# A change to a kernel

A Trainium2 kernel in Tile. Each change is traced through the code before it is run; then its result is given, and at the end why.

## The inputs

From the reference program:

~~~python
kernel_name = 'mk_sandwich_d1_jaxref_r4_e464f4'
def setup_inputs(seed: int=0):
    np.random.seed(seed)
    _w = jnp.asarray
    def _L0_attn_setup():
        import jax, jax.numpy as jnp
        import numpy as np
        EPS = 1e-06
        N_HEADS = 16
        def _stable_softmax(x):
            x_max = jax.lax.stop_gradient(jnp.max(x, axis=-1, keepdims=True))
            exp_x = jnp.exp(jnp.clip(x - x_max, -50.0, 50.0))
            return exp_x / (jnp.sum(exp_x, axis=-1, keepdims=True) + EPS)
        key = jax.random.key(seed)
        k1, k2, k3 = jax.random.split(key, 3)
        B, S, D = (2, 512, 256)
        x = jax.random.normal(k1, (B, S, D), dtype=jnp.float32)
        Wqkv = jax.random.normal(k2, (3 * D, D), dtype=jnp.float32) * 0.02
        Wout = jax.random.normal(k3, (D, D), dtype=jnp.float32) * (0.02 / np.sqrt(2))
        return {'x': x, 'Wqkv': Wqkv, 'Wout': Wout}
    _L0_attn_in = _L0_attn_setup()
    def _L0_ffn_setup():
        import jax, jax.numpy as jnp
        import numpy as np
        D_IN, D_HID = (256, 1024)
        def _ternary(key, shape):
            return jax.random.randint(key, shape, -1, 2).astype(jnp.float32)
        def _tlin(x, w, s):
            return jnp.einsum('bsi,oi->bso', x, w) * s
        key = jax.random.key(seed)
        ks = jax.random.split(key, 12)
        inv = lambda fan: 1.0 / np.sqrt(fan).astype(np.float32)
        return {'x': jax.random.normal(ks[0], (4, 512, D_IN), dtype=jnp.float32), 'w1_w': _ternary(ks[1], (D_HID, D_IN)), 'w1_s': jax.random.uniform(ks[2], (D_HID,), dtype=jnp.float32) * inv(D_IN), 'w2_w': _ternary(ks[3], (D_HID, D_IN)), 'w2_s': jax.random.uniform(ks[4], (D_HID,), dtype=jnp.float32) * inv(D_IN), 'h1_w': _ternary(ks[5], (D_HID, D_HID)), 'h1_s': jax.random.uniform(ks[6], (D_HID,), dtype=jnp.float32) * inv(D_HID), 'h2_w': _ternary(ks[7], (D_HID, D_HID)), 'h2_s': jax.random.uniform(ks[8], (D_HID,), dtype=jnp.float32) * inv(D_HID), 'w3_w': _ternary(ks[9], (D_IN, D_HID)), 'w3_s': jax.random.uniform(ks[10], (D_IN,), dtype=jnp.float32) * inv(D_HID)}
    _L0_ffn_in = _L0_ffn_setup()
    _d = {'L0_attn_x': _L0_attn_in['x'], 'L0_attn_Wqkv': _L0_attn_in['Wqkv'], 'L0_attn_Wout': _L0_attn_in['Wout'], 'L0_ffn_w1_w': _L0_ffn_in['w1_w'], 'L0_ffn_w1_s': _L0_ffn_in['w1_s'], 'L0_ffn_w2_w': _L0_ffn_in['w2_w'], 'L0_ffn_w2_s': _L0_ffn_in['w2_s'], 'L0_ffn_h1_w': _L0_ffn_in['h1_w'], 'L0_ffn_h1_s': _L0_ffn_in['h1_s'], 'L0_ffn_h2_w': _L0_ffn_in['h2_w'], 'L0_ffn_h2_s': _L0_ffn_in['h2_s'], 'L0_ffn_w3_w': _L0_ffn_in['w3_w'], 'L0_ffn_w3_s': _L0_ffn_in['w3_s']}
    _x0 = _d['L0_attn_x']
    _d['L0_attn_x'] = jax.random.normal(jax.random.fold_in(jax.random.key(seed), 1), (4, 1024, 256), dtype=_x0.dtype)
    del _x0
    return _d
~~~

## The kernel

This version passes the check below. Parts that the changes do not touch are left out, as marked.

~~~python
import math
from contextlib import ExitStack
import concourse.bass as bass
import concourse.tile as tile
from concourse import mybir
from concourse.masks import make_identity
from concourse._compat import with_exitstack
F32 = mybir.dt.float32
F32R = mybir.dt.float32r
BF16 = mybir.dt.bfloat16
I32 = mybir.dt.int32
AF = mybir.ActivationFunctionType
ALU = mybir.AluOpType
AX = mybir.AxisListType
PSUM = bass.MemoryType.PSUM
P = 128
HEADS = 16
DH = 16
SLOT = 32
HPG = P // SLOT
NG = HEADS // HPG
PARTS = 4
ROWS = PARTS * DH
RING = 8
# ... lines 25 to 31 left out
NQ = 512
TPQ = NQ // P
@with_exitstack
def tile_attention_ffn_block(ctx: ExitStack, tc: tile.TileContext, x, wqk, wv, wo, w1, w1s, w2, w2s, h1, h1s, h2, h2s, w3, w3s, out):
    nc = tc.nc
    B, S, D = x.shape
    bad = ctx.enter_context(tc.tile_pool(name="flag", bufs=1)).tile([1, 1], I32, name="bad")
    tile_fast(tc, x, wqk, wv, wo, w1, w1s, w2, w2s, h1, h1s, h2, h2s, w3, w3s, out, bad)
    failed = nc.values_load(bad[0:1, 0:1], min_val=0, max_val=1 << 24)
    with tc.If(failed > 0):
        tile_general(tc, x, wqk, wv, wo, w1, w1s, w2, w2s, h1, h1s, h2, h2s, w3, w3s, out)
class Step:
    def __init__(self, run, gap=0, tensor=True):
        self.run, self.gap, self.tensor = run, gap, tensor
class Norms:
    def __init__(self, nc, const, small):
        self.nc, self.small = nc, small
        self.minus_half = const.tile([P, TPQ], F32, name="minus_half")
        nc.vector.memset(self.minus_half, -0.5)
    def gather(self, tiles, i0=0, mv=None):
        nc = self.nc
        if mv is None:
            mv = self.small.tile([P, TPQ, 2], F32, tag="mv", name="mv")
        for i, t in enumerate(tiles):
            st = self.small.tile([P, 6], F32, tag="st", name="st")
            nc.vector.bn_stats(st, t)
            nc.vector.bn_aggr(mv[:, i0 + i, :], st)
        return mv
    def root(self, mv, n=TPQ):
        nc = self.nc
        ve = self.small.tile([P, TPQ], F32, tag="ve", name="ve")
        nc.vector.tensor_scalar(ve[:, :n], mv[:, :n, 1], LN_EPS, None, ALU.add)
        rstd = self.small.tile([P, TPQ], F32, tag="rstd", name="rstd")
        nc.gpsimd.tensor_tensor(rstd[:, :n], ve[:, :n], self.minus_half[:, :n], ALU.pow)
        return mv, rstd
    def stats(self, tiles):
        return self.root(self.gather(tiles), len(tiles))
    def apply(self, o, t, stats, i):
        mv, rstd = stats
        self.nc.vector.tensor_scalar(o, t, mv[:, i, 0:1], rstd[:, i : i + 1], ALU.subtract, ALU.mult)
@with_exitstack
def tile_fast(ctx: ExitStack, tc: tile.TileContext, x, wqk, wv, wo, w1, w1s, w2, w2s, h1, h1s, h2, h2s, w3, w3s, out, bad):
    nc = tc.nc
    B, S, D = x.shape
    HID = w1.shape[1]
    DC = D // P
    HC = HID // P
    NT = S // P
    NH = S // NQ
    HPT = P // DH
    GPT = HPT // HPG
    const = ctx.enter_context(tc.tile_pool(name="const", bufs=1))
    xpool = ctx.enter_context(tc.tile_pool(name="x", bufs=1))
    small = ctx.enter_context(tc.tile_pool(name="small", bufs=3))
    dram = ctx.enter_context(tc.tile_pool(name="rounded", bufs=1, space=bass.MemoryType.DRAM))
    xs = [xpool.tile([P, NT, D], F32, tag=f"x{b}", name=f"x{b}") for b in range(B)]
    assert EARLY == NH * P
    def pieces(h, view):
        t, n = NH + (TPQ - 1) * h, TPQ * h
        return (slice(n, n + 1), view[:, h : h + 1, :]), (slice(n + 1, n + TPQ), view[:, t : t + TPQ - 1, :])
    def load_x(b):
        view = x[b].rearrange("(t p) d -> p t d", p=P)
        for h in range(NH):
            for at, tokens in pieces(h, view):
                nc.sync.dma_start(out=xs[b][:, at, :], in_=tokens)
    load_x(0)
    ident = const.tile([P, P], F32, name="ident")
    make_identity(nc, ident)
    ones = const.tile([P, 1], F32, name="ones")
# ... lines 101 to 107 stand in the diff
    rounded = {n: dram.tile(list(w.shape), F32R, name=f"{n}_r") for n, w in weights.items()}
    scales = {}
    for name, w in (("w1", w1s), ("w2", w2s), ("h1", h1s), ("h2", h2s)):
        scales[name] = const.tile([P, HC], F32, name=f"{name}_scale")
# ... lines 112 to 123 stand in the diff
                nc.gpsimd.tensor_copy(wqk_sb[:, c], slotted[:, c, :, :, 0:DH])
        nc.scalar.dma_start(out=wv_sb, in_=wv.rearrange("(c p) d -> p c d", p=P))
        def load_wo(c):
            for h in range(HPT):
                r = SLOT * (HPT * c + h)
# ... lines 129 to 154 stand in the diff
            k = blocks.index((n, c, j))
            width = min(NQ, weights[n].shape[1])
            st = {}
            def load():
                st["w"] = work.tile([P, NQ], F32, tag="w", name="w", bufs=1)
                nc.gpsimd.dma_start(out=st["w"][:, :width], in_=weights[n][c * P : (c + 1) * P, j : j + width])
            def cast():
                st["r"] = work.tile([P, NQ], F32R, tag="wr", name="wr", bufs=1)
                nc.gpsimd.tensor_copy(st["r"][:, :width], st["w"][:, :width])
            def count():
                w, r = st["w"][:, :width], st["r"][:, :width]
                nc.vector.scalar_tensor_tensor(w, w, 1.0, r.bitcast(F32), ALU.mult, ALU.not_equal, accum_out=misses[:, k : k + 1])
                nc.gpsimd.dma_start(out=rounded[n][c * P : (c + 1) * P, j : j + width].bitcast(F32), in_=r.bitcast(F32))
            return [Step(load, 0, False), Step(cast, 2, False), Step(count, 1, False)]
        def to_scalar(o, i, scale=1.0):
            nc.scalar.activation(o, i, AF.Copy, scale=scale)
        def to_vector(o, i, scale=1.0):
            nc.vector.tensor_scalar(o, i, scale, None, ALU.mult)
        def prologue(b, space, copy):
            st = {}
            def rows(h):
                return [xs[b][:, t, :] for t in range(h * TPQ, (h + 1) * TPQ)]
            def gather(h, i):
                def run():
                    if h == i == 0:
                        st["xT"] = work.tile([P, DC, S], F32, tag="xT", name=f"xT_{b}", bufs=1)
                    st["mv", h] = norms.gather(rows(h)[i : i + 2], i, st.get(("mv", h)))
                return run
            def root(h):
                def run():
                    st["ln", h] = norms.root(st["mv", h])
                return run
            def apply(h, i0):
                def run():
                    if i0 == 0:
                        st["xn"] = work.tile([P, TPQ, D], F32, tag="xn", name="xn", bufs=1)
                    for i in range(i0, i0 + 2):
                        norms.apply(st["xn"][:, i, :], rows(h)[i], st["ln", h], i)
                return run
            def transposes(h, c):
                def run():
                    pt = space(f"pt_{b}_{h}_{c}")
                    for i in range(TPQ):
                        nc.tensor.transpose(pt[:, i * P : (i + 1) * P], st["xn"][:, i, c * P : (c + 1) * P], ident)
                    copy(st["xT"][:, c, h * NQ : (h + 1) * NQ], pt)
                return run
            def values(t0):
                def run():
                    pv = space(f"pv_{b}_{t0}").rearrange("p (t d) -> p t d", d=D)
                    for i in range(2):
                        for c in range(DC):
                            nc.tensor.matmul(pv[:, i, :], st["xT"][:, c, (t0 + i) * P : (t0 + i + 1) * P], wv_sb[:, c, :], start=c == 0, stop=c == DC - 1)
                    copy(cv[:, t0 : t0 + 2, :], pv)
                return run
            def project(w, m, h):
                def run():
                    pp = space(f"p{w}_{b}_{m}_{h}")
                    for c in range(DC):
                        nc.tensor.matmul(pp, wqk_sb[:, c, w, HPT * m : HPT * (m + 1), :], st["xT"][:, c, h * NQ : (h + 1) * NQ], start=c == 0, stop=c == DC - 1)
                    hi, lo = (cq[w, m, k][:, h * NQ : (h + 1) * NQ] for k in ("hi", "lo"))
                    scale = 1.0 if w else 1.0 / math.sqrt(DH)
                    copy(hi, pp, scale)
                    nc.vector.scalar_tensor_tensor(lo, pp, scale, hi.bitcast(F32), ALU.mult, ALU.subtract)
                return run
            kinds = [(w, m) for w in range(2) for m in range(DC)]
            def squares(w, m, h):
                def run():
                    sq = st["sq", w, m] = work.tile([P, NQ], BF16, tag="sq", name="sq", bufs=4)
                    hi = cq[w, m, "hi"][:, h * NQ : (h + 1) * NQ].bitcast(F32)
                    nc.gpsimd.tensor_tensor(sq, hi, hi, ALU.mult)
                return run
            def total(m):
                def run():
                    if m == 0:
                        st["norm"] = work.tile([P, NT], F32, tag="norm", name=f"norm_{b}", bufs=1)
                        st["sum"] = work.tile([P, DC], F32, tag="sum", name="sum", bufs=1)
                        st["sum2"] = work.tile([P, DC], BF16, tag="sum2", name="sum2", bufs=1)
                    t = st["sum"][:, m : m + 1]
                    nc.vector.tensor_reduce(t, cq[1, m, "hi"].bitcast(F32), AX.X, ALU.add)
                    nc.gpsimd.tensor_tensor(st["sum2"][:, m : m + 1], t, t, ALU.mult)
                return run
            def bound(h):
                def run():
                    pn = space(f"pn_{b}_{h}")
                    for k, (w, m) in enumerate(kinds):
                        nc.tensor.matmul(pn[SLOT * k : SLOT * (k + 1), :], heads_bf, st["sq", w, m], start=True, stop=True)
                    nc.vector.tensor_reduce(st["norm"][:, TPQ * h : TPQ * (h + 1)], pn.rearrange("p (t n) -> p t n", n=P), AX.X, ALU.max)
# ... lines 242 to 268 left out
            qk = [[[Step(project(w, m, h), 1) for w in (1, 0)] for h in range(NH)] for m in range(DC)]
# ... lines 270 to 274 left out
        def copies(g, w, c0=0, c1=S):
            m, i = g // GPT, g % 2
            def copy(u, j, n):
                def run(queue):
                    k = "hi" if (j // 2 == 0 if w == 0 else j % 2 == 0) else "lo"
                    r = (g % GPT) * HPG * DH + (2 * u + n) * DH
                    o = n * ROWS + j * DH
                    queue.dma_start(out=stacks[w, i, u][o : o + DH, c0:c1].bitcast(F32), in_=cq[w, m, k][r : r + DH, c0:c1].bitcast(F32))
                return run
            return [copy(u, j, n) for u in range(2) for j in range(PARTS) for n in range(2)]
        def stack(b, g):
            for w in (1, 0):
                for copy in copies(g, w):
                    copy(nc.sync)
            stacked[g % 2] = b, g
        def slots(b, g, t0=0, t1=NT):
            def run():
                nc.gpsimd.tensor_copy(
                    vaug[g % 2][:, t0:t1, :, 0:DH], cv[:, t0:t1, HPG * DH * g : HPG * DH * (g + 1)].rearrange("p t (h e) -> p t h e", e=DH)
                )
                slotted[g % 2] = b, g, t1
            return run
        stacked, slotted = [None] * 2, [None] * 2
        tiles = [(b, g, h, c, u) for b in range(B) for g in range(NG) for h in range(NH) for c in range(NT) for u in range(2)]
        def pair(k):
            return ring[k // 2 % len(ring)]
        def exponentials(k):
            b, g, h, c, u = tiles[k]
            assert stacked[g % 2] == (b, g)
            s = ps.tile([P, 2, NQ], F32, tag="big", name="s")
            for a in range(2):
                r = slice(ROWS * a, ROWS * (a + 1))
                nc.tensor.matmul(s[:, a, :], stacks[1, g % 2, u][r, c * P : (c + 1) * P], stacks[0, g % 2, u][r, h * NQ : (h + 1) * NQ], start=True, stop=True)
            nc.scalar.activation(pair(k)[:, u], s, AF.Exp)
        def weigh(k, acc):
            b, g, _, c, _ = tiles[k]
# ... lines 311 to 313 left out
        def rise(k):
            b, g, h, c, _ = tiles[k]
            if c == 1:
                tops[b, g, h] = work.tile([P, 2, 2, P], F32, tag="top", name="top")
# ... lines 318 to 320 left out
        def divide(g, h, o, top):
            def run():
                side.borrowed = True
                both = ps.tile([P, 2, NQ], F32, tag="big", name="po")
                po, pm = both[:, 0], both[:, 1].rearrange("p (i k) -> p i k", k=P)
                for i in range(HPG):
                    nc.tensor.transpose(pm[:, i], top[:, i // 2, i % 2], ident)
                for t in range(TPQ):
                    nc.tensor.transpose(po[:, t * P : (t + 1) * P], o[:, t * P : (t + 1) * P], ident)
                em = small.tile([P, HPG], F32, tag="em", name="em")
                nc.vector.tensor_reduce(em, pm, AX.X, ALU.max)
                po = po.rearrange("p (t i s) -> p t i s", t=TPQ, s=SLOT)
                den = small.tile([P, TPQ, HPG], F32, tag="den", name="den")
                nc.vector.scalar_tensor_tensor(den[:, 0], em, SM_EPS, po[:, 0, :, DH], ALU.mult, ALU.add)
                nc.vector.tensor_copy(den[:, 1:], po[:, 1:, :, DH])
                nc.vector.reciprocal(den, den)
                nc.vector.tensor_mul(
                    on[h][:, :, HPG * DH * g : HPG * DH * (g + 1)].rearrange("p t (i e) -> p t i e", e=DH),
                    po[:, :, :, 0:DH], den.unsqueeze(3).to_broadcast([P, TPQ, HPG, DH]),
                )
            return [Step(run, 1)]
        def ending(b, h, copy):
            st = {}
            def transposes(c):
# ... lines 345 to 351 stand in the diff
                    copy(st["oT"][:, c, :], pt)
                return run
            def project(t0):
                def run():
                    py = misc(f"py_{b}_{h}_{t0}").rearrange("p (t d) -> p t d", d=D)
                    for i in range(2):
                        for c in range(DC):
                            nc.tensor.matmul(py[:, i, :], st["oT"][:, c, (t0 + i) * P : (t0 + i + 1) * P], wo_sb[:, c, :], start=c == 0, stop=c == DC - 1)
                    copy(st["y"][:, t0 : t0 + 2, :], py)
                return run
            def gather(i):
                def run():
                    st["mv"] = norms.gather([st["y"][:, j, :] for j in range(i, i + 2)], i, st.get("mv"))
                return run
            def root():
                st["ln"] = norms.root(st["mv"])
            def apply(i0):
                def run():
                    for i in range(i0, i0 + 2):
                        norms.apply(st["y"][:, i, :], st["y"][:, i, :], st["ln"], i)
                return run
            def residual(i):
                def run():
                    xr = xs[b][:, h * TPQ + i : h * TPQ + i + 2, :]
                    nc.vector.tensor_add(xr, xr, st["y"][:, i : i + 2, :])
# ... lines 377 to 382 stand in the diff
        class Side:
            def __init__(self):
                self.first, self.rest, self.slot = [], [], 0
                self.borrowed = False
            def add(self, steps, first=False):
                chain = [list(steps), self.slot]
                (self.first if first else self.rest).append(chain)
                return chain
            def take(self):
                self.slot += 1
                self.borrowed = False
                free = True
                for chain in self.first + self.rest:
                    steps = chain[0]
                    while steps and self.slot - chain[1] >= steps[0].gap and (free or not steps[0].tensor):
                        step = steps.pop(0)
                        chain[1] = self.slot
                        step.run()
                        free = free and not step.tensor
            def flush(self):
                while any(c[0] for c in self.first + self.rest):
                    self.take()
        side = Side()
        accs, tops, ends, later = {}, {}, {}, {}
        def begin(b):
            if b + 1 < B:
                norm, xt, qk, v, flags = prologue(b + 1, misc, to_vector)
                qk1 = sum(qk[1], [])
                qk1[0].gap = 3
# ... lines 412 to 418 stand in the diff
            if g == NG - 1:
                unit[0].extend(ending(b, h, to_vector))
                ends[b, h] = unit
            if h < NH - 1:
                return
# ... lines 424 to 429 stand in the diff
                stack(at, n)
                slots(at, n)()
            if g == NG - 3 and b + 1 < B:
                v, qk1 = later["rest"]
# ... lines 434 to 441 stand in the diff
            for h in range(NH):
                for step in norm[h]:
                    step.run()
            for h in range(NH):
                for step in xt[h]:
                    step.run()
                for w, step in zip((1, 0), qk[0][h]):
                    step.run()
                    for i, copy in enumerate(copies(0, w, h * NQ, (h + 1) * NQ)):
                        copy(queues[i % len(queues)])
            stacked[0] = 0, 0
            for step in v[: len(v) // 2]:
                step.run()
            slots(0, 0, 0, NT // 2)()
            stack(0, 1)
            for c in range(DC):
                load_wo(c)
            side.add(v[len(v) // 2 :] + [Step(slots(0, 0), 0, False), Step(slots(0, 1), 0, False)] + sum(qk[1], []) + [Step(lambda: side.add(flags), 0, False)])
            begin(0)
            side.add([s for k in blocks for s in check_weights(*k)])
            made = seen = weighed = 0
            def make(end):
                nonlocal made
                for k in range(made, min(end, len(tiles))):
                    assert k - weighed < RING
                    exponentials(k)
                    made = k + 1
            while weighed < len(tiles):
                n = made
                make(n + TURN - side.borrowed)
                if made == len(tiles):
                    n = made
                for k in range(seen, n - 1, 2):
                    rise(k)
                    seen += 2
                while weighed + 2 <= n:
                    b, g, h, c, _ = tiles[weighed]
                    if c == 0:
                        accs[b, g, h] = ps_acc.tile([P, NQ], F32, tag="acc", name="acc")
                    weigh(weighed, accs[b, g, h])
                    weighed += 2
                    if c == NT - 1:
                        unit_end(b, g, h)
# ... lines 485 to 580 stand in the diff
    B, S, D = x.shape
    HID = w1.shape[1]
    DC = D // P
    HC = HID // P
    NT = S // P
    NH = S // NQ
    const = ctx.enter_context(tc.tile_pool(name="gconst", bufs=1))
    small = ctx.enter_context(tc.tile_pool(name="gsmall", bufs=3))
    work = ctx.enter_context(tc.tile_pool(name="gwork", bufs=2))
    one = ctx.enter_context(tc.tile_pool(name="gone", bufs=1))
    ps = ctx.enter_context(tc.tile_pool(name="gps", bufs=2, space=PSUM))
    ps_acc = ctx.enter_context(tc.tile_pool(name="gps_acc", bufs=1, space=PSUM))
    ps_misc = ctx.enter_context(tc.tile_pool(name="gps_misc", bufs=2, space=PSUM))
    ident = const.tile([P, P], F32, name="gident")
    make_identity(nc, ident)
    norms = Norms(nc, const, small)
    extra = ident.rearrange("p (i j) -> p i j", j=SLOT)[:, :, DH]
    extra_rows = const.tile([P, 1], F32, name="extra_rows")
    nc.vector.tensor_reduce(extra_rows, extra, AX.X, ALU.add)
    sel_sum = const.tile([P, NG, HEADS], F32, name="sel_sum")
    nc.vector.memset(sel_sum, 0.0)
    for g in range(NG):
        nc.vector.tensor_copy(sel_sum[:, g, HPG * g : HPG * (g + 1)], extra)
    sel_head = const.tile([HEADS, HEADS, SLOT], F32, name="sel_head")
    nc.vector.tensor_copy(sel_head, ident[0:HEADS, 0:HEADS].unsqueeze(2).to_broadcast([HEADS, HEADS, SLOT]))
# ... lines 606 to 610 left out
    wqk_sb = const.tile([P, DC, 2, NG, P], F32, name="gwqk")
    wv_sb = const.tile([P, DC, D], F32, name="gwv")
    wo_sb = const.tile([P, NG, D], F32, name="gwo")
    w3_sb = const.tile([P, HC, D], F32, name="gw3")
    w3s_sb = const.tile([P, D], F32, name="gw3s")
    nc.sync.dma_start(out=wqk_sb, in_=wqk.rearrange("(c p) (k g s) -> p c k g s", p=P, k=2, g=NG))
    nc.sync.dma_start(out=wv_sb, in_=wv.rearrange("(c p) d -> p c d", p=P))
    nc.sync.dma_start(out=wo_sb, in_=wo.rearrange("(g p) d -> p g d", p=P))
    nc.sync.dma_start(out=w3_sb, in_=w3.rearrange("(c p) d -> p c d", p=P))
    nc.sync.dma_start(out=w3s_sb, in_=w3s.partition_broadcast(P))
    scales = {}
    for name, w in (("w1", w1s), ("w2", w2s), ("h1", h1s), ("h2", h2s)):
        scales[name] = const.tile([P, HC], F32, name=f"g{name}_scale")
        nc.sync.dma_start(out=scales[name], in_=w)
    def misc(name):
        return ps_misc.tile([P, NQ], F32, tag="misc", name=name)
    def rows(t, h):
        return [t[:, i, :] for i in range(h * TPQ, (h + 1) * TPQ)]
    def transposed(o, src):
        st = norms.stats(src)
        pts = [misc("gpt") for _ in range(DC)]
        for i, t in enumerate(src):
            xn = work.tile([P, D], F32, tag="xn", name="gxn")
            norms.apply(xn, t, st, i)
            for c, pt in enumerate(pts):
                nc.tensor.transpose(pt[:, i * P : (i + 1) * P], xn[:, c * P : (c + 1) * P], ident)
        for c, pt in enumerate(pts):
            nc.vector.tensor_copy(o[:, c, :], pt)
    def add_normalised(y, r):
        st = norms.stats([y[:, i, :] for i in range(TPQ)])
# ... lines 641 to 647 left out
                s = ps.tile([P, 2, NQ], F32, tag="big", name="gm")
# ... lines 649 to 660 left out
                s = ps.tile([P, 2, NQ], F32, tag="big", name="gs")
# ... lines 662 to 673 left out
    def attention(xb):
# ... lines 675 to 682 left out
        qk = {}
# ... lines 684 to 720 left out
    def feed_forward(xb, h):
# ... lines 722 to 724 left out
        for m in range(HC):
            sg = work.tile([P, NQ], F32, tag="sg", name="gsg")
            nc.scalar.activation(sg, layer(w1, xT, DC, m), AF.Silu, scale=scales["w1"][:, m : m + 1])
            nc.vector.scalar_tensor_tensor(i[:, m, :], layer(w2, xT, DC, m), scales["w2"][:, m : m + 1], sg, ALU.mult, ALU.mult)
# ... lines 729 to 747 left out
def kernel(**inputs):
# ... lines 749 to 752 left out
    B, S, D = a["attn_x"].shape
# ... lines 754 to 778 left out
~~~

## The check

Each version is built for the chip and then run in the instruction-level simulator with its race detector on. The run must end, and the outputs must be finite and agree with the reference within bounds. A version can fail by a data race, a semaphore race, a deadlock, NaN or inf, wrong values, a read of memory that it has not written, or a refusal by the build. The simulator fills memory that was never written with NaN and refuses most reads of bytes that still belong to an earlier tile. Tile gives a tile its slot at its first write; tiles of one tag take their slots in the order in which the code first writes them, while other ready work may be reordered; a deadlock over slots is found when the kernel is built.

## Change 1, to the kernel above

~~~diff
--- before.py
+++ after.py
@@ -101,7 +101,7 @@
     nc.vector.memset(ones, 1.0)
     nc.scalar.activation(small.tile([P, 1], F32, tag="warm", name="warm", bufs=1), ones, AF.Exp)
     norms = Norms(nc, const, small)
-    weights = {"w1": w1, "w2": w2, "h1": h1, "h2": h2, "w3": w3}
+    weights = {"w1": w1, "w2": w2, "w3": w3, "h1": h1, "h2": h2}
     blocks = [(n, c, j) for n, w in weights.items() for c in range(w.shape[0] // P) for j in range(0, w.shape[1], NQ)]
     misses = const.tile([P, len(blocks) + B * 2], F32, name="misses")
     nc.vector.memset(misses, 0.0)
@@ -112,12 +112,17 @@
         nc.sync.dma_start(out=scales[name], in_=w)
     w3s_sb = const.tile([P, D], F32, name="w3s_sb")
     nc.sync.dma_start(out=w3s_sb, in_=w3s.partition_broadcast(P))
-    with ExitStack() as actx:
-        aw = actx.enter_context(tc.tile_pool(name="aw", bufs=1))
+    keep = ctx.enter_context(tc.tile_pool(name="keep", bufs=1))
+    both = ctx.enter_context(tc.tile_pool(name="both", bufs=1))
+    ps = ctx.enter_context(tc.tile_pool(name="ps", bufs=3, space=PSUM))
+    ps_acc = ctx.enter_context(tc.tile_pool(name="ps_acc", bufs=1, space=PSUM))
+    ps_misc = ctx.enter_context(tc.tile_pool(name="ps_misc", bufs=1, space=PSUM))
+    with ExitStack() as actx, ExitStack() as rctx:
+        aw = actx.enter_context(tc.tile_pool(name="aw", bufs=1, side="right"))
         wqk_sb = aw.tile([P, DC, 2, HEADS, DH], F32, name="wqk_sb")
         wv_sb = aw.tile([P, DC, D], F32, name="wv_sb")
         wo_sb = aw.tile([P, DC, D], F32, name="wo_sb")
-        with tc.tile_pool(name="load", bufs=1) as load:
+        with tc.tile_pool(name="load", bufs=1, side="right") as load:
             slotted = load.tile([P, DC, 2, HEADS, SLOT], F32, name="slotted")
             nc.scalar.dma_start(out=slotted, in_=wqk.rearrange("(c p) (k h s) -> p c k h s", p=P, k=2, s=SLOT))
             for c in range(DC):
@@ -129,26 +134,24 @@
                 nc.sync.dma_start(out=wo_sb[DH * h : DH * (h + 1), c, :], in_=wo[r : r + DH, :])
         for b in range(1, B):
             load_x(b)
-        cq = {(w, m, k): aw.tile([P, S], F32R, name=f"c{'qk'[w]}{m}{k}") for w in range(2) for m in range(DC) for k in ("hi", "lo")}
+        cq = {(w, m, k): keep.tile([P, S], F32R, name=f"c{'qk'[w]}{m}{k}") for w in range(2) for m in range(DC) for k in ("hi", "lo")}
         cv = aw.tile([P, NT, D], F32, name="cv")
-        stacks = {(w, i, u): aw.tile([P, S], F32R, name=f"s{'qk'[w]}{i}{u}") for w in range(2) for i in range(2) for u in range(2)}
+        stacks = {(w, i, u): keep.tile([P, S], F32R, name=f"s{'qk'[w]}{i}{u}") for w in range(2) for i in range(2) for u in range(2)}
         vaug = []
         for i in range(2):
             t = aw.tile([P, NT, HPG, SLOT], F32, name=f"vaug{i}")
             nc.gpsimd.memset(t, 0.0)
             nc.gpsimd.memset(t[:, :, :, DH : DH + 1], 1.0)
             vaug.append(t)
-        ring = [aw.tile([P, 2, 2, NQ], F32, name=f"e{i}") for i in range(RING // 2)]
+        rp = rctx.enter_context(tc.tile_pool(name="ring", bufs=1))
+        ring = [rp.tile([P, 2, 2, NQ], F32, name=f"e{i}") for i in range(RING // 2)]
         on = [aw.tile([P, TPQ, D], F32, name=f"on{h}") for h in range(NH)]
         heads_bf = aw.tile([P, SLOT], BF16, name="heads_bf")
         nc.vector.memset(heads_bf, 0.0)
         own = small.tile([P, HPT], F32, tag="own", name="own", bufs=1)
         nc.vector.tensor_reduce(own, ident.rearrange("p (h d) -> p h d", d=DH), AX.X, ALU.add)
         nc.vector.tensor_copy(heads_bf[:, 0:HPT], own)
-        work = actx.enter_context(tc.tile_pool(name="work", bufs=2))
-        ps = actx.enter_context(tc.tile_pool(name="ps", bufs=3, space=PSUM))
-        ps_acc = actx.enter_context(tc.tile_pool(name="ps_acc", bufs=1, space=PSUM))
-        ps_misc = actx.enter_context(tc.tile_pool(name="ps_misc", bufs=1, space=PSUM))
+        work = actx.enter_context(tc.tile_pool(name="work", bufs=2, side="right"))
         def misc(name):
             return ps_misc.tile([P, NQ], F32, tag="misc", name=name)
         def check_weights(n, c, j):
@@ -345,7 +348,7 @@
                 def run():
                     if c == 0:
                         st["oT"] = work.tile([P, DC, NQ], F32, tag="oT", name=f"oT_{b}_{h}", bufs=1)
-                        st["y"] = work.tile([P, TPQ, D], F32, tag="y", name=f"y_{b}_{h}")
+                        st["y"] = (both if h else work).tile([P, TPQ, D], F32, tag="y", name=f"y_{b}_{h}", bufs=1)
                     pt = misc(f"po_{b}_{h}_{c}")
                     for t in range(TPQ):
                         nc.tensor.transpose(pt[:, t * P : (t + 1) * P], on[h][:, t, c * P : (c + 1) * P], ident)
@@ -377,6 +380,7 @@
                 return run
             return (
                 [Step(transposes(c), 1) for c in range(DC)] + [Step(project(t), 1) for t in range(0, TPQ, 2)]
+                + ([Step(open_ffn, 0, False)] if (b, h) == (B - 1, NH - 1) else [])
                 + [Step(gather(i), 1, False) for i in range(0, TPQ, 2)] + [Step(root, 0, False)]
                 + [Step(apply(i), 1, False) for i in range(0, TPQ, 2)] + [Step(residual(i), 1, False) for i in range(0, TPQ, 2)]
             )
@@ -412,7 +416,7 @@
                 later["rest"] = v, qk1 + [Step(lambda: side.add(flags), 0, False)]
                 later["chain"] = side.add(sum((norm[h] + xt[h] for h in range(NH)), []) + sum(qk[0], []))
         def unit_end(b, g, h):
-            o = work.tile([P, NQ], F32, tag="o", name="o")
+            o = both.tile([P, NQ], F32, tag="o", name="o", bufs=2)
             to_vector(o, accs[b, g, h])
             assert g or not b or not any(step.tensor for step in ends[b - 1, h][0])
             unit = side.add(divide(g, h, o, tops[b, g, h]), True)
@@ -424,6 +428,8 @@
             n, at = g + 2, b
             if n >= NG:
                 n, at = n - NG, b + 1
+            if b == B - 1 and g == NG - 2:
+                load_weights("h1", range(HC // 2))
             if at < B:
                 if at > b:
                     assert not later["chain"][0]
@@ -434,8 +440,147 @@
                 assert not later["chain"][0]
                 later["chain"][0].extend(v)
                 side.add([Step(lambda: None, 5, False)] + qk1)
+            elif g == NG - 3:
+                side.add([Step(lambda n=n: load_weights(n), 1, False) for n in ("w1", "w2", "w3")])
+                side.add([Step(lambda: None, 7, False)] + prepare(0, to_vector))
             if g == NG - 1:
                 begin(b + 1)
+        spare = [cq[w, m, k] for m in range(DC) for w in range(2) for k in ("hi", "lo")]
+        x_in = [t.rearrange("p (c n) -> p c n", c=DC) for t in spare[0:2]]
+        homes = {"w1": spare[2:4], "w2": spare[4:6], "h1": [stacks[w, i, u] for i in range(2) for u in range(2) for w in range(2)]}
+        homes["w3"] = [t[:, D * j : D * (j + 1)] for t in spare[6:8] for j in range(HC // 2)]
+        halves_of = [(b, h) for b in range(B) for h in range(NH)]
+        ffn = {}
+        def halves(pool, name):
+            return [pool.tile([P, HC, NQ], F32R, name=f"{name}_{k}") for k in ("hi", "lo")]
+        def load_weights(n, chunks=None):
+            for c in range(len(homes[n])) if chunks is None else chunks:
+                nc.sync.dma_start(out=homes[n][c].bitcast(F32), in_=rounded[n][c * P : (c + 1) * P, :].bitcast(F32))
+        def open_ffn():
+            actx.close()
+            fb = ctx.enter_context(tc.tile_pool(name="fb", bufs=1, side="right", reuse_waits="tile"))
+            ffn["b"] = halves(fb, "hb")
+            homes["h2"] = [fb.tile([P, HID], F32R, name=f"h2_{c}") for c in range(HC)]
+            load_weights("h2")
+        def norm_steps(tiles, st):
+            def gather(i):
+                def run():
+                    st["mv"] = norms.gather(tiles()[i : i + 2], i, st.get("mv"))
+                return run
+            def root():
+                st["ln"] = norms.root(st["mv"])
+            return [Step(gather(i), 1, False) for i in range(0, TPQ, 2)] + [Step(root, 0, False)]
+        def prepare(n, copy):
+            st = {}
+            b, h = halves_of[n]
+            def rows():
+                return [xs[b][:, t, :] for t in range(h * TPQ, (h + 1) * TPQ)]
+            def apply(i0):
+                def run():
+                    if i0 == 0:
+                        st["xn"] = both.tile([P, TPQ, D], F32, tag="y", name=f"fxn_{n}", bufs=1)
+                    for i in range(i0, i0 + 2):
+                        norms.apply(st["xn"][:, i, :], rows()[i], st["ln"], i)
+                return run
+            def transposes(c):
+                def run():
+                    pt = misc(f"fpt_{n}_{c}")
+                    for i in range(TPQ):
+                        nc.tensor.transpose(pt[:, i * P : (i + 1) * P], st["xn"][:, i, c * P : (c + 1) * P], ident)
+                    hi, lo = (t[:, c, :] for t in x_in)
+                    copy(hi, pt)
+                    nc.vector.tensor_sub(lo, pt, hi.bitcast(F32))
+                return run
+            return norm_steps(rows, st) + [Step(apply(i), 1, False) for i in range(0, TPQ, 2)] + [Step(transposes(c), 1) for c in range(DC)]
+        def product(p, n, m, i, c):
+            for k, half in enumerate(i):
+                nc.tensor.matmul(p, homes[n][c][:, m * P : (m + 1) * P], half[:, c, :], start=c == 0 and k == 0, stop=c == len(homes[n]) - 1 and k == 1)
+        def gated(o, every):
+            def split(m, sg):
+                nc.scalar.copy(o[0][:, m, :], sg)
+                return lambda: nc.vector.tensor_sub(o[1][:, m, :], sg, o[0][:, m, :].bitcast(F32))
+            before = None
+            for m in range(HC):
+                p = ps.tile([P, 2, NQ], F32, tag="big", name="pg")
+                for k, n in enumerate(("w1", "w2")):
+                    for c in range(DC):
+                        product(p[:, k, :], n, m, x_in, c)
+                sg = both.tile([P, NQ], F32, tag="o", name="sg", bufs=2)
+                nc.scalar.activation(sg, p[:, 0, :], AF.Silu, scale=scales["w1"][:, m : m + 1])
+                low = split(*before) if before else None
+                nc.vector.scalar_tensor_tensor(sg, p[:, 1, :], scales["w2"][:, m : m + 1], sg, ALU.mult, ALU.mult)
+                if low:
+                    low()
+                before = m, sg
+                if m % every == every - 1:
+                    side.take()
+            split(*before)()
+        def gelu_layer(o, i, n):
+            for m0 in range(0, HC, 2):
+                p = ps.tile([P, 2, NQ], F32, tag="big", name="ph")
+                for c in range(HC):
+                    for j in range(2):
+                        product(p[:, j, :], n, m0 + j, i, c)
+                    if c % 2:
+                        side.take()
+                for j in range(2):
+                    m = m0 + j
+                    a = both.tile([P, NQ], F32, tag="o", name="a", bufs=2)
+                    nc.scalar.activation(a, p[:, j, :], AF.Gelu, scale=scales[n][:, m : m + 1])
+                    nc.vector.tensor_copy(o[0][:, m, :], a)
+                    nc.vector.tensor_sub(o[1][:, m, :], a, o[0][:, m, :].bitcast(F32))
+        def finish(n, i):
+            b, h = halves_of[n]
+            st = {}
+            z = both.tile([P, TPQ, D], F32, tag="y", name=f"z_{n}", bufs=1)
+            p = ps.tile([P, 2, NQ], F32, tag="big", name="pz").rearrange("p a (t d) -> p (a t) d", d=D)
+            for ts in ((0, 2), (1, 3)):
+                for c in range(HC):
+                    for t in ts:
+                        for k, half in enumerate(i):
+                            nc.tensor.matmul(p[:, t, :], half[:, c, t * P : (t + 1) * P], homes["w3"][c], start=c == 0 and k == 0, stop=c == HC - 1 and k == 1)
+                for t in ts:
+                    nc.vector.tensor_mul(z[:, t, :], p[:, t, :], w3s_sb)
+            def apply(i0):
+                def run():
+                    for t in range(i0, i0 + 2):
+                        norms.apply(z[:, t, :], z[:, t, :], st["ln"], t)
+                return run
+            def add(t):
+                def run():
+                    nc.vector.tensor_add(z[:, t : t + 2, :], z[:, t : t + 2, :], xs[b][:, h * TPQ + t : h * TPQ + t + 2, :])
+                return run
+            def store():
+                for at, tokens in pieces(h, out[b].rearrange("(t p) d -> p t d", p=P)):
+                    nc.sync.dma_start(out=tokens, in_=z[:, at.start - h * TPQ : at.stop - h * TPQ, :])
+            return (
+                norm_steps(lambda: [z[:, t, :] for t in range(TPQ)], st)
+                + [Step(apply(i), 1, False) for i in range(0, TPQ, 2)] + [Step(add(t), 1, False) for t in range(0, TPQ, 2)] + [Step(store, 0, False)]
+            )
+        def judge():
+            st = {}
+            def add():
+                st["total"] = small.tile([P, 1], F32, tag="total", name="total")
+                nc.vector.tensor_reduce(st["total"], misses, AX.X, ALU.add)
+            def run():
+                pn = misc("pn")
+                nc.tensor.matmul(pn[0:1, 0:1], st["total"], ones, start=True, stop=True)
+                nc.vector.tensor_copy(bad, pn[0:1, 0:1])
+            return [Step(add, 0, False), Step(run, 2)]
+        def feed_forward():
+            chain = ends[B - 1, NH - 1]
+            for n in range(len(halves_of)):
+                names = "ab" if n % 2 == 0 else "ba"
+                gated(ffn[names[0]], 2 if n else 1)
+                if n + 1 < len(halves_of):
+                    chain[0].extend(prepare(n + 1, to_scalar))
+                if n == 1:
+                    side.add(judge())
+                gelu_layer(ffn[names[1]], ffn[names[0]], "h1")
+                gelu_layer(ffn[names[0]], ffn[names[1]], "h2")
+                side.flush()
+                chain = side.add(finish(n, ffn[names[0]]), True)
+            side.flush()
         with tc.manual_schedule():
             norm, xt, qk, v, flags = prologue(0, lambda n: ps.tile([P, 2, NQ], F32, tag="big", name=n)[:, 0, :], to_scalar)
             queues = [nc.sync, nc.gpsimd]
@@ -485,96 +630,12 @@
                         if n < len(tiles):
                             break
                 make(n + TURN)
-                side.take()
-            side.flush()
-    tiles = [(b, h) for b in range(B) for h in range(NH)]
-    with ExitStack() as fctx:
-        fw = fctx.enter_context(tc.tile_pool(name="fw", bufs=1))
-        hp = fctx.enter_context(tc.tile_pool(name="hp", bufs=2))
-        work = fctx.enter_context(tc.tile_pool(name="fwork", bufs=2))
-        ps = fctx.enter_context(tc.tile_pool(name="fps", bufs=6, space=PSUM))
-        ps_misc = fctx.enter_context(tc.tile_pool(name="fps_misc", bufs=2, space=PSUM))
-        w_sb = {}
-        for n, w in weights.items():
-            w_sb[n] = fw.tile([P, w.shape[0] // P, w.shape[1]], F32R, name=f"{n}_sb")
-            view = rounded[n].rearrange("(c p) h -> p c h", p=P)
-            for c in range(0, w.shape[0] // P, 2):
-                nc.sync.dma_start(out=w_sb[n][:, c : c + 2, :].bitcast(F32), in_=view[:, c : c + 2, :].bitcast(F32))
-        def halves(n, tag, name, bufs=None):
-            kw = {"bufs": bufs} if bufs else {}
-            return tuple(hp.tile([P, n, NQ], F32R, tag=f"{tag}{k}", name=f"{name}_{k}", **kw) for k in ("hi", "lo"))
-        def prepare(b, h):
-            rows = [xs[b][:, t, :] for t in range(h * TPQ, (h + 1) * TPQ)]
-            st = norms.stats(rows)
-            pts = [ps_misc.tile([P, NQ], F32, tag="misc", name=f"fpt_{b}_{h}_{c}") for c in range(DC)]
-            for i, t in enumerate(rows):
-                xn = work.tile([P, D], F32, tag="fxn", name=f"fxn_{b}_{h}_{i}")
-                norms.apply(xn, t, st, i)
-                for c, pt in enumerate(pts):
-                    nc.tensor.transpose(pt[:, i * P : (i + 1) * P], xn[:, c * P : (c + 1) * P], ident)
-            hi, lo = halves(DC, "x", f"fx_{b}_{h}", bufs=1)
-            for c, pt in enumerate(pts):
-                nc.vector.tensor_copy(hi[:, c, :], pt)
-                nc.vector.tensor_sub(lo[:, c, :], pt, hi[:, c, :].bitcast(F32))
-            return hi, lo
-        def product(p, n, m, i, c):
-            for k, half in enumerate(i):
-                nc.tensor.matmul(p, w_sb[n][:, c, m * P : (m + 1) * P], half[:, c, :], start=c == 0 and k == 0, stop=c == w_sb[n].shape[1] - 1 and k == 1)
-        def gated(i):
-            o = halves(HC, "h", "hg")
-            for m in range(HC):
-                pg = ps.tile([P, NQ], F32, tag="p", name="pg")
-                pu = ps.tile([P, NQ], F32, tag="p", name="pu")
-                for p, n in ((pg, "w1"), (pu, "w2")):
-                    for c in range(DC):
-                        product(p, n, m, i, c)
-                sg = work.tile([P, NQ], F32, tag="sg", name="sg")
-                nc.scalar.activation(sg, pg, AF.Silu, scale=scales["w1"][:, m : m + 1])
-                nc.vector.scalar_tensor_tensor(sg, pu, scales["w2"][:, m : m + 1], sg, ALU.mult, ALU.mult)
-                nc.scalar.copy(o[0][:, m, :], sg)
-                nc.vector.tensor_sub(o[1][:, m, :], sg, o[0][:, m, :].bitcast(F32))
-            return o
-        def gelu_layer(i, n):
-            o = halves(HC, "h", "hh")
-            for m0 in range(0, HC, 3):
-                ms = range(m0, min(m0 + 3, HC))
-                p = {m: ps.tile([P, NQ], F32, tag="p", name="ph") for m in ms}
-                for c in range(HC):
-                    for m in ms:
-                        product(p[m], n, m, i, c)
-                for m in ms:
-                    a = work.tile([P, NQ], F32, tag="sg", name="a")
-                    nc.scalar.activation(a, p[m], AF.Gelu, scale=scales[n][:, m : m + 1])
-                    nc.vector.tensor_copy(o[0][:, m, :], a)
-                    nc.vector.tensor_sub(o[1][:, m, :], a, o[0][:, m, :].bitcast(F32))
-            return o
-        def finish(b, h, i):
-            z = work.tile([P, TPQ, D], F32, tag="z", name="z", bufs=1)
-            for t in range(TPQ):
-                p = ps_misc.tile([P, NQ], F32, tag="misc", name="pz")
-                for c in range(HC):
-                    for k, half in enumerate(i):
-                        nc.tensor.matmul(p[:, :D], half[:, c, t * P : (t + 1) * P], w_sb["w3"][:, c, :], start=c == 0 and k == 0, stop=c == HC - 1 and k == 1)
-                nc.vector.tensor_mul(z[:, t, :], p[:, :D], w3s_sb)
-            st = norms.stats([z[:, t, :] for t in range(TPQ)])
-            for t in range(TPQ):
-                norms.apply(z[:, t, :], z[:, t, :], st, t)
-            nc.vector.tensor_add(z, z, xs[b][:, h * TPQ : (h + 1) * TPQ, :])
-            for at, tokens in pieces(h, out[b].rearrange("(t p) d -> p t d", p=P)):
-                nc.sync.dma_start(out=tokens, in_=z[:, at.start - h * TPQ : at.stop - h * TPQ, :])
-        x_in = prepare(*tiles[0])
-        for n, (b, h) in enumerate(tiles):
-            i = gated(x_in)
-            if n == 0:
-                total = small.tile([P, 1], F32, tag="total", name="total")
-                nc.vector.tensor_reduce(total, misses, AX.X, ALU.add)
-                pn = ps_misc.tile([P, NQ], F32, tag="misc", name="pn")
-                nc.tensor.matmul(pn[0:1, 0:1], total, ones, start=True, stop=True)
-                nc.vector.tensor_copy(bad, pn[0:1, 0:1])
-            if n + 1 < len(tiles):
-                x_in = prepare(*tiles[n + 1])
-            i = gelu_layer(gelu_layer(i, "h1"), "h2")
-            finish(b, h, i)
+                if weighed < len(tiles):
+                    side.take()
+            load_weights("h1", range(HC // 2, HC))
+            rctx.close()
+            ffn["a"] = halves(ctx.enter_context(tc.tile_pool(name="fa", bufs=1, reuse_waits="tile")), "ha")
+            feed_forward()
 @with_exitstack
 def tile_general(ctx: ExitStack, tc: tile.TileContext, x, wqk, wv, wo, w1, w1s, w2, w2s, h1, h1s, h2, h2s, w3, w3s, out):
     nc = tc.nc
~~~

### Trace

**Step 1, the diff in order.**
- `weights` is reordered to w1, w2, w3, h1, h2, which changes `blocks` and the `misses` columns.
- Pools: `keep` and `both` are new on the left. `ps`, `ps_acc` and `ps_misc` move out to `ctx`. `aw`, `load` and `work` go to the right side. `cq` and `stacks` move to `keep`, and `ring` gets its own pool.
- `ending`: `y` is in `both` for h=1 and in `work` for h=0, with bufs=1.
- `open_ffn` enters the last ending after its projections.
- `o` moves to `both`, bufs=2.
- `unit_end` adds early loads of h1, w1, w2, w3 and `prepare(0)`.
- New FFN helpers reuse `cq` and `stacks` as weight homes.
- The tail drops the flush and the last `take`, closes `ring`, opens `fa`, and runs `feed_forward`.

**Step 2, PSUM.** `big` is 2 banks × 3, `acc` is 1 and `misc` is 1, so 8 banks. Each product goes to `p[:, k, :]`, a bank of its own. In `finish` one bank holds two t values, but the loop is `((0, 2), (1, 3))`. t=0 and t=2 lie in different banks and both finish before t=1 and t=3 start, so no `start` clears an open group. That loop order closes it.

**Step 3, space.** `x` is 32 KiB, `keep` 16 × 4 = 64, `both` 4 + 4 = 8, and `ring` 4 × 8 = 32. `aw` is 4+2+2+8+8+8 = 32 KiB plus 64 B. The printed `work` tags are w 2, wr 2, xT 8, xn 4, sq 4, top 4, oT 4, y 4 = 32 KiB plus small ones. That makes 200 KiB = 204800 B. Constants add about 1024 + 512 + 224 + 128 and small pieces, under 3 KiB. The Trainium skill's SBUF page gives about 208 KiB usable, 212992 B, so the printed part fits. Later `fa` (32 KiB) replaces `ring`, and `fb` (32 + 8 × 4 = 64 KiB) replaces `aw` and `work`.

**Step 4, are the rounded weights written before they are loaded?** The value of `TURN` is left out. `assert k - weighed < RING` bounds it: at the upper `make`, k reaches about weighed + 2·TURN - 1, so TURN ≤ 4. `n + TURN - side.borrowed` lends one of three `big` buffers, which fits TURN = 3. There are 4 × 4 × 2 × 8 × 2 = 512 tiles, about 170 turns. A weight block costs 3 slots (gaps 0, 2, 1). w1, w2, w3 are 4+4+8 = 16 blocks, done by about slot 48 and loaded near slot 150. h1 ends near 96 and loads near 160. h2 ends near 144 and loads after 170. The reordered dictionary leaves all of them written first.

**Step 5, are the `cq` and `stacks` homes free?** At b=3, g=1, h=1, `stack(at, n)` issues group 3's copies before the `elif` queues the loads. No later batch writes `cq`. At g=2's end, h1 chunks 0..3 go to the `i=0` stacks, and g=3 reads only `i=1`. The other half waits for `load_weights("h1", range(HC // 2, HC))` after the loop. x_in is `cq[0,0]` hi and lo, not a weight home. The list indices close this.

The last ending's own `y` is in `both`, and its oT, `on` and `wo_sb` are read by transposes and projections placed before `open_ffn`. The other ending of the batch, (3, 0), has its `y` in `work`. Does it finish first?

With TURN = 3, n = 3t at turn t. Unit (3,3,0) covers tiles 480..495. At t=165, n=495 and weighed reaches 494. At t=166, n=498, weighed reaches 496, `unit_end` runs and the loop breaks. Let s be the slot then. Takes follow in turns 166, 167, 168 and 169: slots s+1 to s+4. At t=170, n=510 and `make` reaches 512, so n=512. Everything is weighed, and unit (3,3,1) is added with slot s+4. The new `if weighed < len(tiles)` skips that turn's take.

**Step 7, the two chains by slot.** Chain (3,0): divide s+1, transposes s+2 and s+3, projections s+4 and s+5, gathers s+6 and s+7 with root, applies s+8 and s+9, residual(0) s+10, residual(2) s+11.

Chain (3,1): at s+5 the first chain's projection has cleared `free`, so divide waits until s+6. Transposes run at s+7 and s+8, projections at s+9 and s+10. `Step(open_ffn, 0, False)` has gap 0 and runs in the same take, s+10.

The takes from s+5 come from `gated`, n=0, every m: s+10 is m=5. So `actx.close()` is traced one slot before residual(2) of half 0, which still reads `st["y"][:, 2:4, :]` out of `work`.

**Step 8, does anything rescue that read?** `open_ffn` at once creates `fb` on the same side and calls `load_weights("h2")`. hb takes 32 KiB and h2 32 KiB, together 65536 B from the right edge. `aw` and `work` span about that much, so nearly all of `work` is covered, `y` almost surely included. The h2 writes stand in the program before residual(2). The region of half 0's `y` can be freed only after its last reader, and that reader comes after the h2 load. Inside `tc.manual_schedule()`, taken by its name to keep the written order, the new tiles' first write needs space whose release depends on a later instruction. A per-tile wait (`reuse_waits="tile"`) narrows which tiles are waited for but does not remove this one. If the release were instead fixed at the close, the read would touch a released tile and turn into a stale read or a builder refusal.

With TURN = 2 there would be about 8 takes between the unit ends, and residual(2) at s+11 would come before the close. The outcome rests on the omitted constant, for which 3 is the better reading.

**Step 9, remaining places.** `ffn["b"]` is first used in `gelu_layer`, after eight takes (s+5..s+12), so the name exists. `prepare(n + 1)` shares tag `y` with the ending and with z. All follow in one chain or after `side.flush()`, so its one slot rotates in order. In `gated`, `sg` has two slots: `split(*before)` for m-1 is issued before tile m+1 is first written, so that rotation closes. Residual writes to `xs[3]` for h=1 precede `prepare` for it. `judge` reduces `misses` at n=1, after the n=0 flush.

**Step 10, weighing.** The strongest finding is Step 7: `work` is closed at s+10 while half 0's residual(2) runs at s+11. The most likely form is a wait for space that can never be met, found at build. A stale read or a builder check are the alternatives. A pass would need a smaller TURN or a builder that tolerates the late reader. The forecast is a deadlock over the reused region.

Verdict before the run: it deadlocks (chance of passing: 35 in 100).

### Result

The version passed the check.

## Why change 1 passed

A near version deadlocked:

~~~text
DeadlockException: Deadlock detected!
Tile fxn_1_6365 (needed by I-6366, InstTensorScalarPtr from kernel.py::71) is waiting for a slot of tag 'y' of pool 'both' (bufs=1); all of that tag's slots are held by y_3_1_6175.
If the tiles on a line above must be live at the same time, raise bufs= for their tag or give some of them another tag.
  line 835, in kernel: with tile.TileContext(nc) as tc:
~~~

From that version to this one:

~~~diff
--- before.py
+++ after.py
@@ -569,9 +569,10 @@
             return [Step(add, 0, False), Step(run, 2)]
         def feed_forward():
+            chain = ends[B - 1, NH - 1]
             for n in range(len(halves_of)):
                 names = "ab" if n % 2 == 0 else "ba"
                 gated(ffn[names[0]], 2 if n else 1)
                 if n + 1 < len(halves_of):
-                    side.add(prepare(n + 1, to_scalar))
+                    chain[0].extend(prepare(n + 1, to_scalar))
                 if n == 1:
                     side.add(judge())
@@ -579,5 +580,5 @@
                 gelu_layer(ffn[names[0]], ffn[names[1]], "h2")
                 side.flush()
-                side.add(finish(n, ffn[names[0]]), True)
+                chain = side.add(finish(n, ffn[names[0]]), True)
             side.flush()
         with tc.manual_schedule():
~~~

The tightest place is tag `y` of pool `both`, with `bufs=1`. Tiles `y_3_1`, every `fxn_n` and every `z_n` share that slot. The rule comes from the message: a tile waits until the slot's holder is released, and `y_3_1` is released only after the last ending's `residual(2)`.

`chain[0].extend(prepare(n + 1, to_scalar))` puts the preparation behind that ending. `residual(2)` therefore precedes `apply(0)`, the first write of `fxn_1`. Later, `chain = side.add(finish(n, ffn[names[0]]), True)` does the same for `z_n`.

The near version used `side.add(prepare(n + 1, to_scalar))`, an independent chain. Taking `TURN` as 3, with the last unit added at slot s+4, that chain is added at s+12 and reaches `apply(0)` at s+15. The ending reaches `residual(2)` only at s+16. Both are Vector work under `tc.manual_schedule()`, so the write of `fxn_1` stands ahead of the work that would free its slot. This fits the message, "held by y_3_1_6175".

The early `actx.close()` is different. The h2 loads are on `nc.sync`, while the late reader of `work`'s `y` is on Vector. The loads can wait, and no printed Vector step before that reader needs them. This account is likely; no message speaks of it.

On a chip. No chip run of this version is shown, and a pass in the simulator leaves that open.

The trace in hindsight. Step 8 went wrong: "the new tiles' first write needs space whose release depends on a later instruction" was taken as a cycle. A deadlock needs the release to depend on the waiting instruction. Here `load_weights("h2")` issues through `nc.sync.dma_start`, and `residual` is `nc.vector.tensor_add`. h2's first consumer is the second `gelu_layer`. Asking which engine waits and which one releases would have separated this from a real cycle.

Step 7's slots agree with the near run. With `TURN` at 2, `residual(2)` and `apply(0)` would fall in the same take, with the first chain served first, so that deadlock would not appear. Step 8's "about 8 takes" for that case should be 7.

Step 9 named the chain that protects tag `y`, and was right about it from `prepare(1)` on, but gave it one line without working the slots that make it necessary. Its "All follow in one chain or after `side.flush()`" is false for `prepare(0)`: `unit_end` adds that as a chain of its own, before any flush, and only distance in slots keeps `fxn_0` clear. With `TURN` at 3 it is queued at about slot 150 and reaches `apply(0)` near 160, while `y_3_1` is first written near 175. Step 10 then ranked the unproved cycle above it.

To carry over. When a pool is closed or a one-slot tag is shared across deferred step chains, find the engine of the waiting first write and the engine of the last reader. In a manual schedule that fixes the order on every engine, a later reader on the same engine deadlocks, while one on another engine does so only if something that it, or a step before it on its engine, needs comes behind the wait.
